# A change to a kernel

A Trainium2 kernel in raw Bass for eight cores. Each change is traced through the code before it is run; then its result is given, and at the end why.

## The inputs

From the reference program:

~~~python
kernel_name = 'mk_macaron_d2_jaxref_1024_849f6d'
~~~

The reference program's inputs, by name, type and shape, before any split over the cores:

~~~text
L0_attn_x: float32 [16, 2048, 1024]
L0_attn_wq: float32 [1024, 1024]
L0_attn_wk: float32 [1024, 1024]
L0_attn_wv: float32 [1024, 1024]
L0_attn_w1: float32 [4096, 1024]
L0_attn_b1: float32 [4096]
L0_attn_w2: float32 [1024, 4096]
L0_attn_b2: float32 [1024]
L0_attn_g1: float32 [1024]
L0_attn_be1: float32 [1024]
L0_attn_g2: float32 [1024]
L0_attn_be2: float32 [1024]
L0_ffn_w_up: float32 [4096, 1024]
L0_ffn_w_down: float32 [1024, 4096]
L1_attn_Wq: float32 [1024, 1024]
L1_attn_bq: float32 [1024]
L1_attn_Wk: float32 [1024, 1024]
L1_attn_bk: float32 [1024]
L1_attn_Wv: float32 [1024, 1024]
L1_attn_bv: float32 [1024]
L1_attn_Wo: float32 [1024, 1024]
L1_ffn_ln_gamma: float32 [1024]
L1_ffn_ln_beta: float32 [1024]
L1_ffn_fc1_q: int32 [1024, 4096]
L1_ffn_fc1_scales: float32 [8, 4096]
L1_ffn_fc1_bias: float32 [4096]
L1_ffn_fc2_q: int32 [4096, 1024]
L1_ffn_fc2_scales: float32 [32, 1024]
L1_ffn_fc2_bias: float32 [1024]
~~~

## The kernel

This version passes the check below. Parts that the changes do not touch are left out, as marked.

~~~python
import numpy as np
import ml_dtypes
import concourse.bass as bass
import concourse.mybir as mybir
from concourse.bass_utils import run_bass_kernel_spmd
F32 = mybir.dt.float32
BF16 = mybir.dt.bfloat16
I32 = mybir.dt.int32
ALU = mybir.AluOpType
ACTF = mybir.ActivationFunctionType
AXX = mybir.AxisListType.X
NCORES = 8
B, S, D, FF = 16, 2048, 1024, 4096
# ... lines 14 to 25 left out
    def one(self):
        self.n += 1
        return self.h
    def mark(self, *key):
        assert key not in self.at, key
        self.at[key] = self.n
    def after(self, *key):
        return self.h, (1 if self.old is None else self.old[key])
class Ring:
# ... lines 35 to 43 left out
    def take(self, *key):
        s = self.i % len(self.h)
        self.i += 1
        self.n[s] += 16
        self.at[key] = (s, self.n[s])
        return self.h[s]
    def mark(self, *key):
        self.at[key] = tuple(self.n)
    def after(self, *key):
        s, v = (0, 16) if self.old is None else self.old[key]
        return self.h[s], v
    def all_after(self, *key):
        n = (16,) * len(self.h) if self.old is None else self.old[key]
        return [(h, v) for h, v in zip(self.h, n) if v > 0]
class Banks:
# ... lines 59 to 63 left out
    def ends(self, width):
        if width == 2 and self.i % 2:
            self.i += 1
        return [f for f in self.freed[self.i % 4:self.i % 4 + width] if f is not None]
    def take(self, key, width, ev, *end):
        b = self.i % 4
        for j in range(width):
            self.freed[b + j] = (ev, end)
        self.i += width
        self.at[key] = b
        return self.buf[:, b * 512:(b + width) * 512]
# ... lines 75 to 77 left out
    def pair(self, *key):
        b = self.at[key]
        return self.buf[:, b * 512:min(b + 2, 4) * 512]
# ... lines 81 to 86 left out
V_BQ, V_BK, V_BV = 144, 152, 160
# ... lines 88 to 92 left out
KIND = {"F1": "l0", "I": "gb", "F3": "l0", "F4": "l1", "F6": "l1"}
UP = {"F1": "s_wup", "F3": "s_wup", "I": "s_w1", "F4": "s_fc1", "F6": "s_fc1"}
DN = {"F1": "s_wdn", "F3": "s_wdn", "I": "s_w2", "F4": "s_fc2", "F6": "s_fc2"}
# ... lines 96 to 102 stand in the diff
BOUNDARY = (4, 19)
def kind(n):
    return KIND[STG[n]]
# ... lines 106 to 110 left out
    for what, hf, p in (("k", 0, 15), ("v", 0, 21), ("k", 1, 27), ("v", 1, 33)):
# ... lines 112 to 161 left out
def pieces_at(n, i):
    out = []
    if i < 32:
        if i % 2 == 0:
            out.append((("up", n, i // 2), (n, i + 1)))
    else:
        hf, (g, tp) = (i - 32) // 16, DNORD[(i - 32) % 16]
        if tp == 0:
            out.append((("dn", n, hf * 8 + g), (n, 32 + hf * 16 + DNORD.index((g, 1)))))
# ... lines 171 to 174 left out
    if s is not None and s % 2 == 0:
        out.append((("wq", n, s // 2), (n, i + 1)))
    s = qk_at(n, i)
    if s is not None and s % 2 == 0:
        out.append((("qk", n, s // 2), (n, i + 1)))
# ... lines 180 to 187 left out
INDEX = {p: k for k, (p, _) in enumerate(PIECES)}
ENDS = {}
for _k, (_p, _end) in enumerate(PIECES):
    ENDS.setdefault(_end, []).append(_k)
NTERN = 32
def staged_at(n, i):
    out = []
    if q0_at(n, i) is not None:
        out.append(("ph", n, q0_at(n, i)))
    if qk_at(n, i) is not None:
        out.append(("qk", n, qk_at(n, i)))
    if vp_at(n, i):
        out.append(("vp", n, vp_at(n, i)[0] * 4 + vp_at(n, i)[1]))
    return out
STAGED = [s for n in range(NS) for i in range(PTS) for s in staged_at(n, i)]
STAGED_I = {s: k for k, s in enumerate(STAGED)}
# ... lines 204 to 210 left out
def units(R):
    b = key_blocks(R)
    return [b[u:u + 2] for u in range(0, len(b), 2)]
def nkeys(R):
    return sum(key_blocks(R))
def bottom(R):
    return R // 64 % 4 >= 2
NR = 512
def weigh(n, i):
    if kind(n) == "l1":
        return 0.65 if i < 32 else 1.0
    return 1.0 if 36 <= i <= 61 else 0.0
def av_at(k):
# ... lines 224 to 241 stand in the diff
    share = np.cumsum([w for _, w in points])
    at = np.searchsorted(share / share[-1], cost[:-1] / cost[-1] - 1e-9, side="left")
    for (what, _), a in zip(work, at):
        out.setdefault(points[min(int(a), len(points) - 1)][0], []).append(what)
def steps():
# ... lines 247 to 249 left out
          if (n == 30 and i >= 46) or 30 < n < 38 or (n == 38 and i < 15)]
    out = {}
    spread(events(0, 256), pa, out)
# ... lines 253 to 261 stand in the diff
         ("Wo_p", "s_Wo", 4)]
CAST = [(s, d, k, k == n - 1) for s, d, n in CASTS for k in range(n)]
CAST_AT = {}
for _k in range(len(CAST)):
    _q = 34 + 3 * _k if _k < 12 else \
        84 + 7 * (_k - 12) if _k < 44 else 11 * PTS + 32 + 8 * (_k - 44) + (16 if _k >= 56 else 0)
    CAST_AT.setdefault((_q // PTS, _q % PTS), []).append(_k)
# ... lines 269 to 273 left out
class Kern:
    def __init__(self, old):
        nc = self.nc = bass.Bass("TRN2", target_bir_lowering=False, dynamic_dma_scratch_size=4096)
        old = old or {}
        self.M = Ev(nc, "mm", old.get("M"))
        self.A = Ev(nc, "act", old.get("A"))
        self.V = Ev(nc, "dve", old.get("V"))
        self.P = Ev(nc, "pool", old.get("P"))
# ... lines 282 to 285 left out
        self.S = Ring(nc, "st", 8, old.get("S"))
# ... lines 287 to 302 left out
        dram("identb", (128, 128), BF16)
# ... lines 304 to 307 left out
        for n, shape, dt in (("s_wup", (16, 128, 2048), BF16), ("s_wdn", (16, 128, 2048), BF16),
# ... lines 309 to 314 left out
                             ("s_phq", (NT, 128, DC * TT), BF16), ("s_ao", (NT, 128, DC * TT), BF16),
# ... lines 316 to 323 left out
        self.identb = sb("identbT", 128, BF16)
# ... lines 325 to 334 left out
        self.main, self.side = Banks(self.pb), Banks(self.ps)
# ... lines 336 to 338 left out
    def new(self, name, cols, dtype):
        self.off = (self.off + 63) & ~63
        t = self.at(name, self.off, cols, dtype)
        self.off += cols * mybir.dt.size(dtype)
        return t
    def layouts(self):
        self.off = ht0 = (self.off + 63) & ~63
        self.ht = self.new("ht", FC * TT, BF16)
        self.x2t = self.new("x2t", DC * TT, BF16)
        self.off = x0 = (self.off + 63) & ~63
        self.xb = [self.new(f"xb{i}", 4 * D, F32) for i in range(2)]
        self.wring = [self.new(f"wr{i}", 2048, BF16) for i in range(RING)]
        self.off = xn0 = (self.off + 63) & ~63
        self.kb = self.new("kb", 2048, BF16)
        self.vb = self.new("vb", 4 * 516, BF16)
        self.xn = self.at("xn", xn0, 4 * D, BF16)
        self.off = zt = (self.off + 63) & ~63
        self.z = [self.new(f"z{i}", D, F32) for i in range(2)]
# ... lines 357 to 361 left out
        self.kvacc = self.new("kvacc", 1032, F32)
        self.kvbf = self.new("kvbf", 1032, BF16)
        self.junk = self.at("junk", kv0, 2048, BF16)
        self.off = spare = (self.off + 63) & ~63
        self.ex = [self.new(f"ex{i}", TT, F32) for i in range(2)]
        self.ev = [self.new(f"ev{i}", TT, BF16) for i in range(4)]
        self.spare = self.at("spare", spare, 2048, F32)
        self.off = b0 = (self.off + 63) & ~63
        self.bias = self.new("bias", D, F32)
        self.tm = self.at("tm", b0, 2048, BF16)
        self.ao = [self.new(f"ao{i}", 256, BF16) for i in range(2)]
        self.bnA = self.new("bnA", 48, F32)
        self.bnB = self.new("bnB", 48, F32)
        self.sA = self.new("sA", 64, F32)
# ... lines 376 to 382 stand in the diff
        self.x2a = self.new("x2a", DC * TT, BF16)
# ... lines 384 to 390 stand in the diff
        self.vp = [self.new(f"vp{i}", 2048, BF16) for i in range(2)]
        self.qi = [self.at(f"qi{i}", d0 + 20480 * i, 2048, I32) for i in range(2)]
        self.qs = [self.at(f"qs{i}", d0 + 20480 * i + 8192, 2048, F32) for i in range(2)]
# ... lines 394 to 397 left out
        self.raw = [self.at(f"raw{i}", o, 2048, F32) for i, o in enumerate(offs)]
    def x(self, n, tc, lo=0, hi=D):
        return self.xb[n % 2][:, tc * D + lo:tc * D + hi]
    def ring(self, i):
        return self.main if i < 32 else self.side
    def turner(self, R, u):
        return self.A if ("t", R, u) in TURNED_BY_SCALAR else self.V
    def bank(self, *key):
        return (self.main if key in self.main.at else self.side).of(*key)
    def vec(self, col):
        return self.vecs[:, col:col + 1]
# ... lines 409 to 414 left out
def tensor_total(e, K, w):
    e.wait_ge(*K.V.after("abssum", w))
    wait_banks(e, K.side)
    bank = K.side.take(("total", w), 1, K.V, "thr", w)
    e.matmul(bank[:, 0:1], K.ones[:, :], K.thr[:, 4 + w:5 + w], start=True, stop=True
             ).then_inc(K.M.one(), 1)
    K.M.mark("total", w)
# ... lines 422 to 427 left out
def tensor_up(e, K, n, f):
# ... lines 429 to 435 left out
    bank = K.main.take(("up", n, f), 1, K.A, "act", n, f)
# ... lines 437 to 469 left out
def tensor_ss(e, K, n):
    e.wait_ge(*sums(K, n).after("hs", n, FC - 1))
    wait_banks(e, K.side)
    bank = K.side.take(("ss", n), 1, K.V, "ss", n)
# ... lines 474 to 478 left out
def tensor_tr(e, K, ring, what, v, c):
    if c == 0:
        e.wait_ge(*K.V.after("ap", what, v, 3))
    wait_banks(e, ring)
    bank = ring.take(("tr", what, v, c), 1, K.A, "x2", what, v, c)
# ... lines 484 to 489 left out
def tensor_kv(e, K, n, what, hf, i4):
# ... lines 491 to 496 left out
    wait_banks(e, K.side)
    bank = K.side.take(("kv", n, what, hf, i4), 1, K.V if what == "k" else K.A,
                       "kv", n, what, hf, i4)
# ... lines 500 to 508 left out
def tensor_kvm(e, K, ring, n, hf, j):
# ... lines 510 to 513 left out
    wait_banks(e, ring)
    bank = ring.take(("kvm", n, hf, j), 1, K.V, "kvm", n, hf, j)
# ... lines 516 to 524 left out
def tensor_q0(e, K, n, h):
# ... lines 526 to 529 left out
    wait_banks(e, K.side)
    bank = K.side.take(("q0", n, h), 1, K.V, "q0", n, h)
# ... lines 532 to 539 left out
def tensor_msg(e, K, v, tc, j):
# ... lines 541 to 543 left out
    wait_banks(e, K.side)
    bank = K.side.take(("msg", v, tc, j), 1, K.V, "msg", v, tc, j)
# ... lines 546 to 551 left out
def tensor_qk(e, K, ring, n, j):
# ... lines 553 to 558 left out
    wait_banks(e, ring)
    bank = ring.take(("qk", n, j), 1, K.A if j < 8 else K.V, "qk", n, j)
# ... lines 561 to 568 left out
def tensor_vp(e, K, n, hf, i4):
# ... lines 570 to 574 left out
    wait_banks(e, K.side)
    bank = K.side.take(("vp", n, u), 1, K.A, "vp", n, u)
# ... lines 577 to 585 left out
def tensor_wo(e, K, ring, v, hf, tc):
# ... lines 587 to 592 left out
    wait_banks(e, ring)
    bank = ring.take(("wo", v, hf, tc), 1, K.V, "wo", v, hf, tc)
# ... lines 595 to 603 left out
def tensor_scores(e, K, R, u):
    p, qc, h = R // 8, R % 8 // 2, R % 2
    kp, qp = K.kp[p % 2], K.qp[p % 2]
    if R % 8 == 0 and u == 0:
        for name in ("ka", "qa", "qb"):
            e.wait_ge(*K.L.after(name, p))
# ... lines 610 to 616 stand in the diff
        lo, k0 = b * 64, h * 1024 + u * 512
        i = e.matmul(bank[:, b * 512:b * 512 + w], qp[lo:lo + 64, q], kp[lo:lo + 64, k0:k0 + w],
                     start=True, stop=not diag)
        if diag:
            i = e.matmul(bank[:, b * 512 + w - 128:b * 512 + w], K.identb[:, :], K.maskn[:, :],
                         start=False, stop=True)
# ... lines 623 to 634 stand in the diff
    a, b = (4 * g + h) % 6, (4 * g + 2 + h) % 6
    return min(a, b), max(a, b), a > b
def tensor_av(e, K, ring, g):
    p, R = g // 2, 4 * g
    for r in range(R, R + 4):
        for u in range(len(units(r))):
# ... lines 641 to 647 stand in the diff
        for h in range(2):
            lo, hi, turned = av_rows(g, h)
            w = vp[:, c * 128 + h * 64:c * 128 + (h + 1) * 64]
# ... lines 651 to 654 left out
                             start=(c == 0), stop=(c == n1 - 1))
            else:
                b, o = (lo, 0) if turned else (hi, 128)
# ... lines 658 to 663 stand in the diff
    if i < 32:
        tensor_up(e, K, n, i)
    else:
# ... lines 667 to 671 left out
    for what in STEPS.get((n, i), []):
        if what[0] == "s":
            tensor_scores(e, K, *what[1:])
        if what[0] == "t":
            tensor_turn(e, K, K.ring(i), *what[1:])
        if what[0] == "av":
            tensor_av(e, K, K.ring(i), what[1])
    if post_of(n) and i in POST_TR:
        tensor_tr(e, K, K.ring(i), "post", n, POST_TR.index(i))
    if kv_at(n, i):
        tensor_kv(e, K, n, *kv_at(n, i))
    if kvm_at(n, i):
        tensor_kvm(e, K, K.ring(i), n, *kvm_at(n, i))
    if q0_at(n, i) is not None:
        tensor_q0(e, K, n, q0_at(n, i))
    if qk_at(n, i) is not None:
        tensor_qk(e, K, K.ring(i), n, qk_at(n, i))
    if vp_at(n, i):
        tensor_vp(e, K, n, *vp_at(n, i))
    if wo_at(n, i):
        tensor_wo(e, K, K.ring(i), n + 1, *wo_at(n, i))
    if msg_at(n, i):
        tensor_msg(e, K, n + 1, *msg_at(n, i))
    if n + 1 < NS and i in PRE[n + 1].tr:
        tensor_tr(e, K, K.ring(i), "pre", n + 1, PRE[n + 1].tr.index(i))
    K.M.mark("pt", n, i)
def tensor_program(e, K):
    for h, v in K.Q.all_after("const"):
        e.wait_ge(h, v)
    for c in range(8):
        tensor_tr(e, K, K.side, "pre", 0, c)
# ... lines 703 to 707 left out
for _k in range(RING, NTERN):
    _n, _i = PIECES[_k - RING][1]
    TERN_AT.setdefault(max(_i + 1, 32 if _k >= 16 else 0), []).append(_k)
def own(e, ev):
    e.wait_ge(ev.h, ev.n)
def vector_abssum(e, K, w):
    e.wait_ge(*K.A.after("abs", w, 15))
    e.tensor_reduce(K.thr[:, 4 + w:5 + w], K.thr[:, 8:24], AXX, ALU.add).then_inc(K.V.one(), 1)
    K.V.mark("abssum", w)
def vector_thr(e, K, w):
    bank, nel = K.side.of("total", w), FF * D
    e.wait_ge(*K.M.after("total", w))
    e.tensor_scalar(K.thr[:, 2 * w:2 * w + 1], bank[:, 0:1], 0.5 / nel, None, ALU.mult
                    ).then_inc(K.V.one(), 1)
    e.tensor_scalar(K.thr[:, 2 * w + 1:2 * w + 2], bank[:, 0:1], -0.5 / nel, None, ALU.mult
                    ).then_inc(K.V.one(), 1)
    K.V.mark("thr", w)
def vector_tern(e, K, k):
# ... lines 726 to 731 left out
    own(e, K.V)
    e.tensor_scalar(K.tm[:, :], raw[:, :], K.thr[:, 2 * w + 1:2 * w + 2], None, ALU.is_lt
                    ).then_inc(K.V.one(), 1)
    own(e, K.V)
    e.scalar_tensor_tensor(K.wring[k % RING][:, :], raw[:, :], K.thr[:, 2 * w:2 * w + 1],
                           K.tm[:, :], ALU.is_gt, ALU.subtract).then_inc(K.V.one(), 1)
    K.V.mark("tern", k)
def vector_h(e, K, n, f):
# ... lines 740 to 742 left out
    e.scalar_tensor_tensor(K.ht[:, f * TT:(f + 1) * TT], K.th[f % 2][:, :], 1.0,
                           K.uu[f % 2][:, :], ALU.add, ALU.mult).then_inc(K.V.one(), 1)
# ... lines 745 to 751 left out
def gpsimd_hs(e, K, n, f):
    e.wait_ge(*K.A.after("sq", n, f))
    if f:
        own(e, K.P)
        e.tensor_tensor(K.hs[:, :], K.hs[:, :], K.hsq[f % 2][:, :], ALU.add).then_inc(K.P.one(), 1)
# ... lines 757 to 762 left out
def vector_rms(e, K, n):
    e.wait_ge(*K.P.after("rms", n))
# ... lines 765 to 767 left out
    e.reciprocal(K.sh[:, 12:16], K.sh[:, 8:12]).then_inc(K.V.one(), 1)
def vector_dn(e, K, n, hf, tc):
    x = K.x(n, tc, hf * 512, (hf + 1) * 512)
    bank = K.main.of("dn", n, hf, tc)
    e.wait_ge(*K.M.after("dn", n, hf, tc // 2))
    if kind(n) != "l0" and hf == 0:
        e.wait_ge(*K.P.after("xb", n, tc))
# ... lines 775 to 777 left out
    else:
        by = K.sh[:, 12 + tc:13 + tc] if kind(n) == "l0" else 0.125
        e.scalar_tensor_tensor(x, bank, by, x, ALU.mult, ALU.add).then_inc(K.V.one(), 1)
# ... lines 781 to 784 left out
def vector_var(e, K, bn, s, both):
# ... lines 786 to 792 left out
    e.tensor_scalar(w0, var, 0.0, 1e-5, ALU.max, ALU.add).then_inc(K.V.one(), 1)
    if both:
        e.tensor_scalar(w1, var, 0.0, 1.00001, ALU.max, ALU.mult).then_inc(K.V.one(), 1)
        own(e, K.V)
        e.tensor_scalar(w1, w1, 1e-10, None, ALU.add).then_inc(K.V.one(), 1)
    else:
        e.tensor_scalar(w1, var, 1e-30, None, ALU.max).then_inc(K.V.one(), 1)
def vector_fin(e, K, v):
    s = K.sA
    e.wait_ge(*K.P.after("pw", "pre", v))
    if kind(v) == "l0":
# ... lines 804 to 806 left out
        e.reciprocal(s[:, 28:32], s[:, 24:28]).then_inc(K.V.one(), 1)
        return
    mean = s[:, 0:8].rearrange("q (a b) -> q a b", b=2)[:, :, 0:1]
    e.tensor_scalar(s[:, 32:36], s[:, 16:20], 0.5, 1.0, ALU.mult, ALU.add).then_inc(K.V.one(), 1)
# ... lines 811 to 814 left out
    e.tensor_scalar(s[:, 36:40], s[:, 36:40], 0.5, None, ALU.mult).then_inc(K.V.one(), 1)
# ... lines 816 to 825 left out
def vector_ap(e, K, what, v, tc):
# ... lines 827 to 830 left out
    if tc == 0:
        if what == "post":
            e.wait_ge(*K.M.after("tr", "pre", v, 7))
            e.wait_ge(*K.P.after("pw", "post", v))
# ... lines 835 to 840 left out
    e.tensor_scalar(K.xn[:, tc * D:(tc + 1) * D], x, s[:, 2 * tc:2 * tc + 1],
                    s[:, r + tc:r + tc + 1], ALU.subtract, ALU.mult).then_inc(K.V.one(), 1)
    K.V.mark("ap", what, v, tc)
def vector_xp(e, K, v, tc):
    if tc == 0:
        own(e, K.V)
    e.tensor_scalar(K.x(v, tc), K.x(v, tc), K.sA[:, 32 + tc:33 + tc], K.sA[:, 36 + tc:37 + tc],
                    ALU.mult, ALU.subtract).then_inc(K.V.one(), 1)
# ... lines 849 to 861 left out
def vector_k(e, K, n, hf, chunks):
    for i4 in chunks:
# ... lines 864 to 869 left out
        e.scalar_tensor_tensor(K.kb[:, i4 * 512:(i4 + 1) * 512], K.side.of("kv", n, "k", hf, i4),
                               0.0, ex, ALU.max, ALU.add).then_inc(K.V.one(), 1)
# ... lines 872 to 879 left out
    acc, bank = K.kvacc[:, o:o + 258], K.bank("kvm", n, hf, j)[:, 0:258]
# ... lines 881 to 893 left out
def wait_staged(e, K, s):
    k = STAGED_I[s]
    if k >= 4:
        for key in store_keys(STAGED[k - 4]):
            e.wait_ge(*K.S.after(*key))
# ... lines 899 to 907 left out
def vector_z0(e, K, v, tc):
# ... lines 909 to 913 left out
    if tc >= 2:
        e.wait_ge(*K.P.after("xz", v, tc - 2))
    elif kind(v - 1) == "gb":
        e.wait_ge(*K.P.after("xz", v - 1, tc + 2))
    own(e, K.V)
    e.tensor_scalar(K.z[tc % 2][:, :], K.x(v, tc), m[:, tc:tc + 1], m[:, 4 + tc:5 + tc],
                    ALU.subtract, ALU.mult).then_inc(K.V.one(), 1)
def vector_msg(e, K, v, tc, j):
    bank = K.side.of("msg", v, tc, j)
# ... lines 923 to 926 left out
    own(e, K.V)
    e.tensor_scalar(s.rearrange("q (a b) -> q a b", b=1),
                    bank[:, 0:nh * 129].rearrange("q (a w) -> q a w", w=129)[:, :, 128:129],
                    1e-6, None, ALU.add).then_inc(K.V.one(), 1)
    own(e, K.V)
    e.reciprocal(s, s).then_inc(K.V.one(), 1)
    own(e, K.V)
    for m in range(nh):
        h = 3 * j + m
        e.scalar_tensor_tensor(z[:, h * 128:(h + 1) * 128], bank[:, m * 129:m * 129 + 128],
                               s[:, m:m + 1], z[:, h * 128:(h + 1) * 128], ALU.mult, ALU.add
# ... lines 938 to 941 left out
    own(e, K.V)
    for hf in range(2):
        vector_stat(e, K, K.bnA, z[:, hf * 512:(hf + 1) * 512], tc, hf)
    own(e, K.V)
    o = tc * 8
    e.bn_aggr(K.sz[:, o:o + 2], K.bnA[:, tc * 12:(tc + 1) * 12]).then_inc(K.V.one(), 1)
    own(e, K.V)
    e.tensor_scalar(K.sz[:, o + 2:o + 3], K.sz[:, o + 1:o + 2], 0.0, 1e-5, ALU.max, ALU.add
                    ).then_inc(K.V.one(), 1)
    K.V.mark("z", v, tc)
def vector_zap(e, K, v, tc):
# ... lines 953 to 958 left out
    e.wait_ge(*K.P.after("zp", v, tc))
    e.tensor_scalar(K.xn[:, tc * D:(tc + 1) * D], K.z[tc % 2][:, :], K.sz[:, o:o + 1],
                    K.sz[:, o + 3:o + 4], ALU.subtract, ALU.mult).then_inc(K.V.one(), 1)
    K.V.mark("ap", "pre", v, tc)
def vector_qk(e, K, n, j):
# ... lines 964 to 967 left out
    e.tensor_scalar(K.staged(("qk", n, j)), K.bank("qk", n, j), 1.0, K.vec(V_BK + j - 8),
                    ALU.mult, ALU.add).then_inc(K.V.one(), 1)
# ... lines 970 to 977 left out
def vector_deq(e, K, k):
    b = k % 2
    e.wait_ge(*K.L.after("qi", k))
    e.wait_ge(*K.L.after("qs", k))
    if k >= 2:
        e.wait_ge(*K.S.after("qo", k - 2))
# ... lines 984 to 1033 stand in the diff
def vector_turn(e, K, R, u):
    out, bank = turned(K, R, u)
    if R >= 6:
        e.wait_ge(*K.M.after("av", (R - 6) // 4))
    e.wait_ge(*K.M.after("t", R, u))
# ... lines 1039 to 1051 stand in the diff
        vector_dn(e, K, n - 1, 1, 3)
    if kind(n) == "l1" and 1 <= i <= 32:
        vector_h(e, K, n, i - 1)
# ... lines 1055 to 1070 left out
        vector_dn(e, K, n, hf, 2 * tp + 1)
    for what in STEPS.get((n, i), []):
        if what[0] == "s":
            vector_max(e, K, *what[1:])
        if what[0] == "row":
            vector_row(e, K, what[1])
        if what[0] == "t" and what not in TURNED_BY_SCALAR:
            vector_turn(e, K, *what[1:])
    if n + 1 < NS and post_of(n + 1) and 52 <= i < 56:
        own(e, K.V)
        vector_stat(e, K, K.bnB, K.x(n, i - 52, 0, 512), i - 52, 0)
    if n + 1 < NS and post_of(n + 1) and i == 63:
        own(e, K.V)
# ... lines 1084 to 1101 left out
    if q0_at(n, i) is not None:
        vector_q0(e, K, n, q0_at(n, i))
    if qk_at(n, i) is not None:
# ... lines 1105 to 1116 left out
    elif v < NS:
# ... lines 1118 to 1128 left out
def vector_program(e, K):
    V = K.V
    for h, v in K.Q.all_after("const"):
        e.wait_ge(h, v)
    q = K.vecs[:, V_BQ:V_BQ + 8]
    e.tensor_scalar(q, q, 0.125, None, ALU.mult).then_inc(V.one(), 1)
    e.tensor_scalar(K.vecs[:, V_HFC1B:V_HFC1B + 32], K.vecs[:, V_FC1B:V_FC1B + 32], 0.5, None,
                    ALU.mult).then_inc(V.one(), 1)
# ... lines 1137 to 1160 left out
def scalar_up(e, K, n, f):
    A, bank = K.A, K.main.of("up", n, f)
# ... lines 1163 to 1179 left out
    if kind(n) == "l0":
        e.activation(h, bank, ACTF.Gelu).then_inc(A.one(), 1)
    else:
        e.activation(h, bank, ACTF.Gelu, bias=K.vec(V_B1 + f)).then_inc(A.one(), 1)
    A.mark("act", n, f)
    A.mark("h", n, f)
    if kind(n) == "l0":
        if f >= 3:
            e.wait_ge(*sums(K, n).after("hs", n, f - 2))
        elif n:
            if f == 0 and kind(n - 1) == "l0":
                e.wait_ge(*K.M.after("ss", n - 1))
            if f == 0 and kind(n - 1) == "gb":
                e.wait_ge(*K.P.after("xz", n - 1, 3))
# ... lines 1194 to 1198 left out
        e.activation(b[:, :], h, ACTF.Square).then_inc(A.one(), 1)
        A.mark("sq", n, f)
def scalar_tr(e, K, what, v, c):
# ... lines 1202 to 1207 left out
    bank = K.bank("tr", what, v, c)
    if g is None:
        e.activation(out, bank, ACTF.Copy).then_inc(K.A.one(), 1)
    else:
        e.activation(out, bank, ACTF.Identity, scale=K.vec(g + c), bias=K.vec(g + 8 + c)
                     ).then_inc(K.A.one(), 1)
    K.A.mark("x2", what, v, c)
def scalar_k(e, K, n, hf, chunks):
    for i4 in chunks:
        if i4 >= 2:
            e.wait_ge(*K.V.after("kv", n, "k", hf, i4 - 2))
        elif hf:
            e.wait_ge(*K.V.after("kv", n, "k", 0, 2 + i4))
        elif post_of(n - 1) == "F1":
            e.wait_ge(*K.V.after("q0", n - 1, 6 + i4))
        e.wait_ge(*K.M.after("kv", n, "k", hf, i4))
        e.activation(K.ex[i4 % 2][:, :], K.side.of("kv", n, "k", hf, i4), ACTF.Exp
                     ).then_inc(K.A.one(), 1)
        K.A.mark("kex", n, hf, i4)
def scalar_v(e, K, n, hf, i4):
# ... lines 1228 to 1231 left out
    e.activation(K.vb[:, o:o + 516].rearrange("q (h w) -> q h w", h=4)[:, :, 0:128],
                 K.side.of("kv", n, "v", hf, i4).rearrange("q (h w) -> q h w", h=4), ACTF.Copy
                 ).then_inc(K.A.one(), 1)
    K.A.mark("kv", n, "v", hf, i4)
def scalar_q0(e, K, n, h):
# ... lines 1237 to 1241 left out
    e.activation(K.ex[h % 2][:, :], K.side.of("q0", n, h), ACTF.Exp).then_inc(K.A.one(), 1)
    K.A.mark("qex", n, h)
def scalar_qk(e, K, n, j):
# ... lines 1245 to 1248 left out
    e.activation(K.staged(("qk", n, j)), K.bank("qk", n, j), ACTF.Identity, scale=0.125,
                 bias=K.vec(V_BQ + j)).then_inc(K.A.one(), 1)
    K.A.mark("qk", n, j)
def scalar_vp(e, K, n, hf, i4):
    s = ("vp", n, hf * 4 + i4)
    wait_staged(e, K, s)
    e.wait_ge(*K.M.after(*s))
# ... lines 1256 to 1293 stand in the diff
for _j, _i in zip(range(12, 16), (6, 13, 20, 28)):
    ABS_AT.setdefault(_i, []).append(_j)
def scalar_point(e, K, n, i):
    if i < 32:
        scalar_up(e, K, n, i)
    if n == 0:
        for j in ABS_AT.get(i, []):
            scalar_abs(e, K, 1, j)
# ... lines 1302 to 1313 stand in the diff
        scalar_k(e, K, n, *kexp_at(n, i))
    s = kv_at(n, i)
    if s and s[0] == "v":
        scalar_v(e, K, n, s[1], s[2])
    if q0_at(n, i) is not None:
        scalar_q0(e, K, n, q0_at(n, i))
    if qk_at(n, i) is not None:
# ... lines 1321 to 1325 left out
def scalar_program(e, K):
    for h, v in K.Q.all_after("const"):
# ... lines 1328 to 1339 left out
def gpsimd_pw(e, K, what, v):
# ... lines 1341 to 1343 left out
    e.tensor_tensor(s[:, 16:24], s[:, 8:16], K.expo[:, x:x + 8], ALU.pow).then_inc(K.P.one(), 1)
    K.P.mark("pw", what, v)
def gpsimd_rms(e, K, n):
    e.wait_ge(*K.V.after("ss", n))
    e.tensor_tensor(K.sh[:, 4:8], K.sh[:, 0:4], K.expo[:, 0:4], ALU.pow).then_inc(K.P.one(), 1)
    K.P.mark("rms", n)
def gpsimd_z(e, K, v, tc):
    o = tc * 8
    e.wait_ge(*K.V.after("z", v, tc))
    e.tensor_tensor(K.sz[:, o + 3:o + 4], K.sz[:, o + 2:o + 3], K.expo[:, 8:9], ALU.pow
                    ).then_inc(K.P.one(), 1)
    K.P.mark("zp", v, tc)
    x = K.x(v, tc)
    e.tensor_tensor(x, x, K.z[tc % 2][:, :], ALU.add).then_inc(K.P.one(), 1)
    K.P.mark("xz", v, tc)
    if tc == 0:
        e.wait_ge(*K.L.after("bias", "b2", v > 9))
    own(e, K.P)
    e.tensor_tensor(x, x, K.bias[:, :], ALU.add).then_inc(K.P.one(), 1)
    K.P.mark("xb", v, tc)
def gpsimd_xb(e, K, v, tc):
    x = K.x(v, tc)
    if tc == 0:
        e.wait_ge(*K.P.after("bias", v > 19))
    e.wait_ge(*K.V.after("xp", v, tc))
    e.tensor_tensor(x, x, K.bias[:, :], ALU.add).then_inc(K.P.one(), 1)
    K.P.mark("xb", v, tc)
def gpsimd_bias(e, K, n, name):
# ... lines 1372 to 1375 left out
    e.dma_start(out=K.bias[:, :], in_=K.ap[name][:, :]).then_inc(K.L.take("bias", name, n > 12), 16)
    if name == "fc2b":
        e.wait_ge(*K.L.after("bias", name, n > 12))
        e.tensor_scalar(K.bias[:, :], K.bias[:, :], 0.25, None, ALU.mult).then_inc(K.P.one(), 1)
        K.P.mark("bias", n > 12)
        own(e, K.P)
def gpsimd_cast(e, K, k):
    src, dst, j, last = CAST[k]
    e.wait_ge(*K.C.slot())
    e.dma_start(out=K.ap[dst][j, :, :], in_=K.ap[src][j, :, :]).then_inc(K.C.take("cast", k), 16)
    if last:
        K.C.mark(dst)
def gpsimd_deq_load(e, K, k):
    b, j = k % 2, k % 16
    src, scale = (("fc1_p", "fc1s_p"), ("fc2_p", "fc2s_p"))[k // 16]
    if k >= 2:
        e.wait_ge(*K.V.after("deq", k - 2))
    e.wait_ge(*K.L.slot())
    e.dma_start(out=K.qi[b][:, :], in_=K.ap[src][j, :, :]).then_inc(K.L.take("qi", k), 16)
    e.wait_ge(*K.L.slot())
    e.dma_start(out=K.qs[b][:, :], in_=K.ap[scale][j, :, :]).then_inc(K.L.take("qs", k), 16)
def gpsimd_deq(e, K, k):
    e.wait_ge(*K.V.after("deq", k))
    e.wait_ge(*K.S.slot())
    e.dma_start(out=K.ap[("s_fc1", "s_fc2")[k // 16]][k % 16, :, :], in_=K.qo[k % 2][:, :]
                ).then_inc(K.S.take("qo", k), 16)
    if k + 2 < 32:
        gpsimd_deq_load(e, K, k + 2)
    if k == 15:
        K.S.mark("deq1")
    if k == 31:
        K.S.mark("deq")
def gpsimd_ph(e, K, n, h):
    e.wait_ge(*K.V.after("q0", n, h))
    e.wait_ge(*K.S.slot())
    e.dma_start(out=K.ap["s_phq"][TILE[n - 1], :, h * TT:(h + 1) * TT], in_=K.staged(("ph", n, h))
                ).then_inc(K.S.take("ph", n, h, 0), 16)
def gpsimd_qk(e, K, n, j):
    ev, r, t = K.staged(("qk", n, j)), j % 8, TILE[n - 1]
    e.wait_ge(*(K.A if j < 8 else K.V).after("qk", n, j))
    if j < 8:
        e.wait_ge(*K.S.slot())
        e.dma_start(out=K.ap["s_q"][t, 2 * r:2 * r + 2, :, :].rearrange("h d w -> (h d) w"), in_=ev
                    ).then_inc(K.S.take("qk", n, j, 0), 16)
        return
    lo = (t % 2) * 64
    for hh in range(2):
        e.wait_ge(*K.S.slot())
        e.dma_start(out=K.ap["s_k"][t // 4, 2 * r + hh, lo:lo + 64, t % 4 // 2, :],
                    in_=ev[hh * 64:(hh + 1) * 64, :]).then_inc(K.S.take("qk", n, j, hh), 16)
def gpsimd_vp(e, K, n, hf, i4):
# ... lines 1427 to 1429 left out
    e.wait_ge(*K.S.slot())
    e.dma_start(out=K.ap["s_v"][t // 4, hf * 4:hf * 4 + 4, :, c * 128:(c + 1) * 128]
                .rearrange("p q w -> q p w"),
                in_=K.staged(s).rearrange("q (p w) -> q p w", p=4)).then_inc(K.S.take(*s, 0), 16)
    if hf == 1 and i4 == 3:
        K.S.mark("qkv", t)
def gpsimd_kq_load(e, K, p):
    t = p // 8
    if p % 8 == 0:
        for h, v in K.S.all_after("qkv", (1, 1, 2, 3, 5, 5, 6, 7)[t]):
            e.wait_ge(h, v)
    if p >= 2:
        e.wait_ge(*K.M.after("s", 8 * p - 9, len(units(8 * p - 9)) - 1))
# ... lines 1443 to 1445 left out
    e.dma_start(out=kp[:, :].rearrange("q (h b w) -> q h b w", h=2, b=2)[:, :, 0:nb, :],
                in_=K.ap["s_k"][t // 4, p % 8 * 2:p % 8 * 2 + 2, :, 0:nb, :]
                .rearrange("h q b w -> q h b w")).then_inc(K.L.take("ka", p), 16)
    for half, name in enumerate(("qa", "qb")):
        e.wait_ge(*K.L.slot())
        e.dma_start(out=qp[half * 64:(half + 1) * 64, :].rearrange("d (h w) -> d h w", h=2),
                    in_=K.ap["s_q"][t, p % 8 * 2:p % 8 * 2 + 2, :, :].rearrange("h d w -> d h w")
                    ).then_inc(K.L.take(name, p), 16)
def gpsimd_v_load(e, K, p):
    t = p // 8
    nch = 8 if t % 4 <= 1 else (t % 4 + 1) * 4
    if p >= 2:
        e.wait_ge(*K.M.after("av", 2 * p - 3))
    e.wait_ge(*K.L.slot())
    e.dma_start(out=K.vp[p % 2][:, 0:nch * 128], in_=K.ap["s_v"][t // 4, p % 8, :, 0:nch * 128]
                ).then_inc(K.L.take("va", p), 16)
# ... lines 1462 to 1471 stand in the diff
    p = k // 8 + 1
    if k % 8 == 1 and p < NR // 8 and p != 32:
        gpsimd_kq_load(e, K, p)
    if k % 8 == 6 and p < NR // 8 and p != 32:
        gpsimd_v_load(e, K, p)
def gpsimd_point(e, K, n, i):
# ... lines 1478 to 1488 left out
    elif v < NS:
# ... lines 1490 to 1505 left out
    if q0_at(n, i) is not None:
        gpsimd_ph(e, K, n, q0_at(n, i))
    if qk_at(n, i) is not None:
# ... lines 1509 to 1514 left out
    if (n, i) == (15, 44):
        for h, v in K.S.all_after("deq"):
            e.wait_ge(h, v)
        gpsimd_kq_load(e, K, 0)
        gpsimd_v_load(e, K, 0)
# ... lines 1520 to 1527 stand in the diff
    gpsimd_pw(e, K, "pre", 0)
    for n in range(NS):
        for i in range(PTS):
# ... lines 1531 to 1534 left out
def sync_piece(e, K, k):
    piece = PIECES[k][0]
    what, n = piece[0], piece[1]
# ... lines 1538 to 1540 left out
    if piece in FIRST_CAST:
        for h, v in K.C.all_after(FIRST_CAST[piece]):
# ... lines 1543 to 1545 left out
    if piece in (("up", 13, 0), ("dn", 13, 0)):
        for h, v in K.S.all_after("deq1" if what == "up" else "deq"):
# ... lines 1548 to 1550 left out
    elif what == "dn":
        src = K.ap[DN[STG[n]]][piece[2], :, :]
    elif what == "kv":
        src = K.ap["s_wk" if piece[2] == "k" else "s_wv"][piece[3] * 2 + piece[4], :, :]
    elif what in ("vp", "wo"):
        src = K.ap["s_Wv" if what == "vp" else "s_Wo"][piece[2] * 2 + piece[3], :, :]
    elif what == "wq":
# ... lines 1558 to 1561 left out
    e.dma_start(out=K.wring[k % RING][:, :], in_=src).then_inc(K.W.take(*piece), 16)
def sync_tern(e, K, k):
    e.wait_ge(*K.V.after("tern", k))
    e.wait_ge(*K.O.slot())
    e.dma_start(out=K.ap[("s_wup", "s_wdn")[k // 16]][k % 16, :, :], in_=K.wring[k % RING][:, :]
                ).then_inc(K.O.take("tern", k), 16)
def sync_raw(e, K, w, j):
# ... lines 1569 to 1573 left out
    elif w:
# ... lines 1575 to 1578 left out
    e.dma_start(out=dst[:, :], in_=K.ap[("wup_p", "wdn_p")[w]][j, :, :]).then_inc(K.Q.take(*key), 16)
def sync_raw2(e, K, j):
    e.wait_ge(*K.V.after("tern", 16 + j - 10))
    e.wait_ge(*K.Q.slot())
    e.dma_start(out=K.raw_dn(j)[:, :], in_=K.ap["wdn_p"][j, :, :]).then_inc(K.Q.take("raw2", j), 16)
def sync_x(e, K, v):
# ... lines 1585 to 1598 left out
    e.dma_start(out=K.xb[v % 2][:, :].rearrange("q (a f) -> q a f", a=4),
                in_=K.ap[src][t, :, :, :].rearrange("a q f -> q a f")).then_inc(K.X.take("x", v), 16)
def sync_y(e, K, n, tc):
    e.wait_ge(*K.V.after("dn", n, 1, tc))
    e.wait_ge(*K.Y.slot())
    e.dma_start(out=K.ap["y" if STG[n] == "F6" else "s_x"][TILE[n], tc, :, :], in_=K.x(n, tc)
                ).then_inc(K.Y.take("y", n, tc), 16)
def sync_phq(e, K, v):
    u = SLOT_OF["F1", TILE[v]] + 1
    for h in range(8):
        e.wait_ge(*K.S.after("ph", u, h, 0))
# ... lines 1610 to 1614 left out
    e.dma_start(out=K.phq[:, :], in_=K.ap["s_phq"][TILE[v], :, :]).then_inc(K.X.take("phq", v), 16)
def sync_aoin(e, K, v):
# ... lines 1617 to 1621 left out
    e.dma_start(out=K.aoin[:, :], in_=K.ap["s_ao"][t, :, :]).then_inc(K.X.take("aoin", v), 16)
# ... lines 1623 to 1647 left out
def sync_program(e, K):
    Q = K.Q
    dst = {"ones": K.ones, "expo": K.expo, "identb": K.identb, "maskn": K.maskn, "vecs": K.vecs}
    for name in CONSTS:
        e.wait_ge(*Q.slot())
        e.dma_start(out=dst[name][:, :], in_=K.ap[name][:, :]).then_inc(Q.take(name), 16)
# ... lines 1654 to 1672 left out
    K = Kern(old)
# ... lines 1674 to 1691 left out
    K = emit(None)
# ... lines 1693 to 1753 left out
~~~

## The check

Each version is built for the chip and then run in the instruction-level simulator with its race detector on. The run must end, and the outputs must be finite and agree with the reference within bounds. A version can fail by a data race, a semaphore race, a deadlock, NaN or inf, wrong values, a read of memory that it has not written, or a refusal by the build. The simulator fills memory that was never written with NaN and refuses most reads of bytes that still belong to an earlier tile.

## Change 1, to the kernel above

~~~diff
--- before.py
+++ after.py
@@ -96,7 +96,7 @@
 NS = len(STG)
 PTS = 64
 RING = 6
-PRING = 6
+PRING = 4
 DNORD = [(0, 0), (1, 0), (2, 0), (0, 1), (1, 1), (2, 1), (3, 0), (3, 1),
          (4, 0), (4, 1), (5, 0), (5, 1), (6, 0), (7, 0), (6, 1), (7, 1)]
 SLOT_OF = {(s, t): n for n, (s, t) in enumerate(zip(STG, TILE))}
@@ -224,18 +224,21 @@
     g = (k - 8) // 4
     return g if k >= 8 and k % 4 == 0 and g < NR // 4 else None
 def settled_at(k):
-    return [j for j in sorted({k // 2 - 1, (k - 3) // 2})
-            if 0 <= j < NR // 2 and 2 * j + (3 if bottom(2 * j) else 2) == k]
+    g = (k - 6) // 4
+    return g if k >= 6 and k % 4 == 2 and g < NR // 4 else None
+def out_at(k):
+    g = (k - 9) // 4
+    return g if k >= 9 and k % 4 == 1 and g < NR // 4 else None
 def events(lo, hi):
     out = []
     for k in range(lo, hi):
         if k < NR:
             out += [(("s", k, u), 0.4 + sum(w) / 1024) for u, w in enumerate(units(k))]
         out.append((("row", k), 0.0))
-        for j in settled_at(k - 1):
-            out += [(("t", R, u), 0.6) for R in (2 * j, 2 * j + 1) for u in range(len(units(R)))]
         if av_at(k) is not None:
             out.append((("av", av_at(k)), 0.8))
+        if 0 <= k - 2 < NR:
+            out += [(("t", k - 2, u), 0.6) for u in range(len(units(k - 2)))]
     return out
 def spread(work, points, out):
     cost = np.cumsum([0.0] + [c for _, c in work])
@@ -253,9 +256,8 @@
     spread(events(256, NR + 12), pb, out)
     return out
 STEPS = steps()
-def differ_at(k):
-    j = k // 2 - 1
-    return j if k % 2 == 0 and 0 <= j < NR // 2 and bottom(2 * j) else None
+UNITS = [(R, u) for R in range(NR) for u in range(len(units(R)))]
+UNIT = {ru: k for k, ru in enumerate(UNITS)}
 TURNED_BY_SCALAR = set()
 CASTS = [("wk_p", "s_wk", 4), ("wv_p", "s_wv", 4), ("wq_p", "s_wq", 4), ("w1_p", "s_w1", 16),
          ("w2_p", "s_w2", 16), ("Wq_p", "s_Wq", 4), ("Wk_p", "s_Wk", 4), ("Wv_p", "s_Wv", 4),
@@ -376,7 +378,9 @@
         self.sB = self.new("sB", 64, F32)
         self.sz = self.new("sz", 64, F32)
         self.sh = self.new("sh", 16, F32)
-        self.sm = self.new("sm", 96, F32)
+        self.sm = self.new("sm", 40, F32)
+        self.rb = self.new("rb", 16, BF16)
+        self.tmp = self.new("tmp", 256, F32)
         self.thr = self.new("thr", 24, F32)
         self.off = (self.off + 63) & ~63
         at0 = self.off
@@ -384,7 +388,8 @@
         self.phq = self.new("phq", DC * TT, BF16)
         self.aoin = self.phq
         d0 = self.off
-        self.p = [self.new(f"p{i}", 2048, BF16) for i in range(PRING)]
+        self.p = [self.new(f"p{i}", 1024, BF16) for i in range(PRING)]
+        self.su = [self.new(f"su{i}", 1024, F32) for i in range(PRING)]
         self.pt = self.new("pt", 6 * 2048, BF16)
         self.kp = [self.new(f"kp{i}", 2048, BF16) for i in range(2)]
         self.qp = [self.new(f"qp{i}", 1024, BF16) for i in range(2)]
@@ -610,7 +615,7 @@
     q = slice(h * 512 + qc * 128, h * 512 + (qc + 1) * 128)
     blocks = units(R)[u]
     wait_banks(e, K.side, len(blocks))
-    bank = K.side.take(("s", R, u), len(blocks), K.A, "exp", R, u)
+    bank = K.side.take(("s", R, u), len(blocks), K.V, "nm", R, u)
     last = u == len(units(R)) - 1
     for b, w in enumerate(blocks):
         diag = bottom(R) and last and b == len(blocks) - 1
@@ -623,12 +628,12 @@
     i.then_inc(K.M.one(), 1)
     K.M.mark("s", R, u)
 def tensor_turn(e, K, ring, R, u):
-    e.wait_ge(*K.V.after("nrm", R))
+    e.wait_ge(*K.A.after("exp", R, u))
     wait_banks(e, ring)
     bank = ring.take(("t", R, u), 1, K.turner(R, u), "t", R, u).bitcast(BF16)
     for c in range(sum(units(R)[u]) // 128):
-        o = u * 1024 + c * 128
-        i = e.transpose(bank[:, c * 128:(c + 1) * 128], K.p[R % PRING][:, o:o + 128], K.identb[:, :])
+        i = e.transpose(bank[:, c * 128:(c + 1) * 128],
+                        K.p[UNIT[R, u] % PRING][:, c * 128:(c + 1) * 128], K.identb[:, :])
     i.then_inc(K.M.one(), 1)
     K.M.mark("t", R, u)
 def av_rows(g, h):
@@ -641,7 +646,7 @@
             e.wait_ge(*K.turner(r, u).after("t", r, u))
     e.wait_ge(*K.L.after("va", p))
     wait_banks(e, ring)
-    bank = ring.take(("av", g), 1, K.A, "ao", g)
+    bank = ring.take(("av", g), 1, K.V, "ao", g)
     n0, n1 = nkeys(R) // 128, nkeys(R + 2) // 128
     vp = K.vp[p % 2]
     for c in range(n1):
@@ -658,6 +663,15 @@
                 i = e.matmul(bank[h * 64:(h + 1) * 64, o:o + 128], w,
                              K.pt[:, b * 2048 + c * 128:b * 2048 + (c + 1) * 128],
                              start=False, stop=(c == n1 - 1))
+    e.wait_ge(*K.V.after("rc", g))
+    for q in range(2):
+        o = 256 + (1 - q if av_rows(g, 0)[2] else q) * 128
+        for part in range(2):
+            for h in range(2):
+                c = g % 2 * 8 + part * 4 + 2 * q + h
+                i = e.matmul(bank[h * 64:(h + 1) * 64, o:o + 128],
+                             K.rb[:, c:c + 1].broadcast_to([128, 64]), K.identb[:, :],
+                             start=(part == 0), stop=(part == 1))
     i.then_inc(K.M.one(), 1)
     K.M.mark("av", g)
 def tensor_point(e, K, n, i):
@@ -984,50 +998,47 @@
     e.scalar_tensor_tensor(K.qo[b][:, :], K.qi[b][:, :], -128.0, K.qs[b][:, :], ALU.add, ALU.mult
                            ).then_inc(K.V.one(), 1)
     K.V.mark("deq", k)
-NM, LS, MN, DF, FX, FL, SM, RC, FR = 0, 8, 16, 18, 22, 26, 30, 32, 34
+NM, LS, TS, RC = 0, 12, 28, 32
 def vector_max(e, K, R, u):
-    c = NM + R // 2 % 2 * 4 + u * 2 + R % 2
+    k, w, c = UNIT[R, u], sum(units(R)[u]), NM + R % 4 * 3
+    if k >= PRING:
+        e.wait_ge(*K.A.after("exp", *UNITS[k - PRING]))
+    if k == 0:
+        for h, v in K.S.all_after("deq"):
+            e.wait_ge(h, v)
     e.wait_ge(*K.M.after("s", R, u))
-    e.tensor_reduce(K.sm[:, c:c + 1], K.side.pair("s", R, u)[:, 0:sum(units(R)[u])], AXX, ALU.max,
-                    negate=True).then_inc(K.V.one(), 1)
+    e.tensor_scalar(K.su[k % PRING][:, 0:w], K.side.pair("s", R, u)[:, 0:w], -1.0, 3.0e38,
+                    ALU.mult, ALU.min, accum_out=K.sm[:, c + u:c + u + 1]).then_inc(K.V.one(), 1)
     K.V.mark("nm", R, u)
-def vector_diff(e, K, j):
-    s, c = K.sm, NM + j % 2 * 4
-    own(e, K.V)
-    e.tensor_tensor(s[:, MN:MN + 2], s[:, c:c + 2], s[:, c + 2:c + 4], ALU.min
+    if u:
+        own(e, K.V)
+        e.tensor_tensor(K.sm[:, c + 2:c + 3], K.sm[:, c:c + 1], K.sm[:, c + 1:c + 2], ALU.min
+                        ).then_inc(K.V.one(), 1)
+        K.V.mark("mn", R)
+def vector_settle(e, K, g):
+    s, rb, R = K.sm, K.rb, 4 * g + 3
+    e.wait_ge(*K.A.after("exp", R, len(units(R)) - 1))
+    two = s[:, LS + g % 2 * 8:LS + g % 2 * 8 + 8].rearrange("p (r u) -> p r u", u=2)
+    total = two[:, :, 0]
+    if bottom(R):
+        total = s[:, TS:TS + 4]
+        e.tensor_tensor(total, two[:, :, 0], two[:, :, 1], ALU.add).then_inc(K.V.one(), 1)
+        own(e, K.V)
+    e.reciprocal(s[:, RC:RC + 4], total).then_inc(K.V.one(), 1)
+    own(e, K.V)
+    if g >= 2:
+        e.wait_ge(*K.M.after("av", g - 2))
+    c = g % 2 * 8
+    e.tensor_copy(rb[:, c:c + 4], s[:, RC:RC + 4]).then_inc(K.V.one(), 1)
+    own(e, K.V)
+    e.tensor_tensor(rb[:, c + 4:c + 8], s[:, RC:RC + 4], rb[:, c:c + 4], ALU.subtract
                     ).then_inc(K.V.one(), 1)
-    own(e, K.V)
-    for u in range(2):
-        e.tensor_tensor(s[:, DF + 2 * u:DF + 2 * u + 2], s[:, MN:MN + 2],
-                        s[:, c + 2 * u:c + 2 * u + 2], ALU.subtract).then_inc(K.V.one(), 1)
-    K.V.mark("df", j)
-def vector_settle(e, K, j):
-    s, c, R = K.sm, LS + j % 2 * 4, 2 * j + 1
-    e.wait_ge(*K.A.after("exp", R, len(units(R)) - 1))
-    if not bottom(R):
-        e.reciprocal(s[:, RC:RC + 2], s[:, c:c + 2]).then_inc(K.V.one(), 1)
-        K.V.mark("rc", j)
-        return
-    e.wait_ge(*K.A.after("fx", j))
-    e.tensor_tensor(s[:, FL:FL + 4], s[:, FX:FX + 4], s[:, c:c + 4], ALU.mult
+    K.V.mark("rc", g)
+def vector_ao(e, K, g):
+    e.wait_ge(*K.A.after("rb", g))
+    e.tensor_tensor(K.tmp[:, :], K.bank("av", g)[:, 0:256], K.tmp[:, :], ALU.mult
                     ).then_inc(K.V.one(), 1)
-    own(e, K.V)
-    e.tensor_tensor(s[:, SM:SM + 2], s[:, FL:FL + 2], s[:, FL + 2:FL + 4], ALU.add
-                    ).then_inc(K.V.one(), 1)
-    own(e, K.V)
-    e.reciprocal(s[:, RC:RC + 2], s[:, SM:SM + 2]).then_inc(K.V.one(), 1)
-    own(e, K.V)
-    for u in range(2):
-        e.tensor_tensor(s[:, FR + 2 * u:FR + 2 * u + 2], s[:, FX + 2 * u:FX + 2 * u + 2],
-                        s[:, RC:RC + 2], ALU.mult).then_inc(K.V.one(), 1)
-    K.V.mark("rc", j)
-def vector_norm(e, K, R):
-    p = K.p[R % PRING]
-    by = FR if bottom(R) else RC
-    for u, blocks in enumerate(units(R)):
-        w, c = p[:, u * 1024:u * 1024 + sum(blocks)], by + u * 2 + R % 2
-        e.tensor_scalar(w, w, K.sm[:, c:c + 1], None, ALU.mult).then_inc(K.V.one(), 1)
-    K.V.mark("nrm", R)
+    K.V.mark("ao", g)
 def turned(K, R, u):
     w, o = sum(units(R)[u]), R % 6 * 2048 + u * 1024
     return K.pt[:, o:o + w], K.bank("t", R, u).bitcast(BF16)[:, 0:w]
@@ -1039,13 +1050,10 @@
     e.tensor_copy(out, bank).then_inc(K.V.one(), 1)
     K.V.mark("t", R, u)
 def vector_row(e, K, k):
-    if differ_at(k) is not None:
-        vector_diff(e, K, differ_at(k))
-    for j in settled_at(k):
-        vector_settle(e, K, j)
-        own(e, K.V)
-        vector_norm(e, K, 2 * j)
-        vector_norm(e, K, 2 * j + 1)
+    if settled_at(k) is not None:
+        vector_settle(e, K, settled_at(k))
+    if out_at(k) is not None:
+        vector_ao(e, K, out_at(k))
 def vector_point(e, K, n, i):
     if i == 0 and n:
         vector_dn(e, K, n - 1, 1, 2)
@@ -1256,38 +1264,25 @@
     e.activation(K.staged(s), K.side.of(*s), ACTF.Copy).then_inc(K.A.one(), 1)
     K.A.mark(*s)
 def scalar_exp(e, K, R, u):
-    j, w = R // 2, sum(units(R)[u])
-    c = j % 2 * 4 + u * 2 + R % 2
+    k, w, c = UNIT[R, u], sum(units(R)[u]), NM + R % 4 * 3 + (2 if bottom(R) else 0)
+    b = LS + R % 8 * 2 + u
     if R == 0:
         for h, v in K.S.all_after("deq"):
             e.wait_ge(h, v)
-    if R >= PRING and u == 0:
-        e.wait_ge(*K.M.after("t", R - PRING, len(units(R - PRING)) - 1))
-    if j >= 2 and R % 2 == 0 and u == 0:
-        e.wait_ge(*K.V.after("rc", j - 2))
-    e.wait_ge(*K.V.after("nm", R, u))
-    e.activation(K.p[R % PRING][:, u * 1024:u * 1024 + w], K.side.pair("s", R, u)[:, 0:w], ACTF.Exp,
-                 bias=K.sm[:, NM + c:NM + c + 1], accum_out=K.sm[:, LS + c:LS + c + 1]
-                 ).then_inc(K.A.one(), 1)
+    if k >= PRING:
+        e.wait_ge(*K.M.after("t", *UNITS[k - PRING]))
+    if R >= 8 and R % 4 == 0 and u == 0:
+        e.wait_ge(*K.V.after("rc", R // 4 - 2))
+    e.wait_ge(*(K.V.after("mn", R) if bottom(R) else K.V.after("nm", R, 0)))
+    e.activation(K.p[k % PRING][:, 0:w], K.su[k % PRING][:, 0:w], ACTF.Exp, scale=-1.0,
+                 bias=K.sm[:, c:c + 1], accum_out=K.sm[:, b:b + 1]).then_inc(K.A.one(), 1)
     K.A.mark("exp", R, u)
-def scalar_fx(e, K, j):
-    e.wait_ge(*K.V.after("df", j))
-    e.activation(K.sm[:, FX:FX + 4], K.sm[:, DF:DF + 4], ACTF.Exp).then_inc(K.A.one(), 1)
-    K.A.mark("fx", j)
-def scalar_ao(e, K, g):
-    p = g // 2 % 8
-    out, bank = K.ao[g % 2], K.bank("av", g)
+def scalar_rb(e, K, g):
     e.wait_ge(*K.M.after("av", g))
-    if g >= 2:
-        e.wait_ge(*K.S.after("ao", g - 2))
-    if av_rows(g, 0)[2]:
-        for q in range(2):
-            e.activation(out[:, q * 128:(q + 1) * 128], bank[:, (1 - q) * 128:(2 - q) * 128],
-                         ACTF.Identity, bias=K.vec(V_BV + p)).then_inc(K.A.one(), 1)
-    else:
-        e.activation(out[:, :], bank[:, 0:256], ACTF.Identity, bias=K.vec(V_BV + p)
-                     ).then_inc(K.A.one(), 1)
-    K.A.mark("ao", g)
+    if g >= 1:
+        e.wait_ge(*K.P.after("ao", g - 1))
+    e.activation(K.tmp[:, :], K.bank("av", g)[:, 256:512], ACTF.Copy).then_inc(K.A.one(), 1)
+    K.A.mark("rb", g)
 ABS_AT = {}
 for _j in range(12):
     ABS_AT.setdefault(max(4, 2 * _j + 5), []).append(_j)
@@ -1302,12 +1297,11 @@
         if i == 31:
             K.A.mark("abs", 1, 15)
     for what in STEPS.get((n, i), []):
-        if what[0] == "s":
-            scalar_exp(e, K, *what[1:])
+        if what[0] == "s" and what[2] == len(units(what[1])) - 1:
+            for u in range(what[2] + 1):
+                scalar_exp(e, K, what[1], u)
         if what[0] == "av":
-            scalar_ao(e, K, what[1])
-        if what[0] == "row" and differ_at(what[1]) is not None:
-            scalar_fx(e, K, differ_at(what[1]))
+            scalar_rb(e, K, what[1])
     if post_of(n) and i in POST_TR:
         scalar_tr(e, K, "post", n, POST_TR.index(i))
     if kexp_at(n, i):
@@ -1462,10 +1456,20 @@
 def gpsimd_ao(e, K, g):
     p, half = g // 2, g % 2
     o = p % 8 * TT + half * 256
-    e.wait_ge(*K.A.after("ao", g))
+    out, b = K.ao[g % 2], K.vec(V_BV + p % 8)
+    if g >= 2:
+        e.wait_ge(*K.S.after("ao", g - 2))
+    e.wait_ge(*K.V.after("ao", g))
+    if av_rows(g, 0)[2]:
+        for q in range(2):
+            e.tensor_scalar(out[:, q * 128:(q + 1) * 128], K.tmp[:, (1 - q) * 128:(2 - q) * 128], b,
+                            None, ALU.add).then_inc(K.P.one(), 1)
+    else:
+        e.tensor_scalar(out[:, :], K.tmp[:, :], b, None, ALU.add).then_inc(K.P.one(), 1)
+    K.P.mark("ao", g)
+    own(e, K.P)
     e.wait_ge(*K.S.slot())
-    e.dma_start(out=K.ap["s_ao"][p // 8, :, o:o + 256], in_=K.ao[g % 2][:, :]
-                ).then_inc(K.S.take("ao", g), 16)
+    e.dma_start(out=K.ap["s_ao"][p // 8, :, o:o + 256], in_=out[:, :]).then_inc(K.S.take("ao", g), 16)
     if g % 16 == 15:
         K.S.mark("aot", p // 8)
 def gpsimd_row(e, K, k):
@@ -1520,8 +1524,8 @@
     for what in STEPS.get((n, i), []):
         if what[0] == "row":
             gpsimd_row(e, K, what[1])
-        if what[0] == "av":
-            gpsimd_ao(e, K, what[1])
+            if out_at(what[1]) is not None:
+                gpsimd_ao(e, K, out_at(what[1]))
 def gpsimd_program(e, K):
     for h, v in K.Q.all_after("const"):
         e.wait_ge(h, v)
~~~

### Trace

1. Hunks in order.
 - `PRING` goes 6 to 4.
 - `settled_at` works per group of 4 rows at k=4g+6; `out_at` is new at k=4g+9.
 - `events` now puts `t(k-2,u)` after `av`.
 - `UNITS`/`UNIT` number the (row, unit) pairs.
 - `sm` shrinks to 40 columns; `rb`, `tmp` and `su` are new; `p` becomes 4 × 1024 bf16.
 - The score bank is freed by `K.V "nm"`.
 - `tensor_turn` waits on `exp`.
 - The av bank is freed by `K.V "ao"`, and reciprocals go into its columns 256:512.
 - Vector gets `vector_max` with `accum_out`, `vector_settle` and `vector_ao`; `diff` and `norm` go.
 - Scalar gets a new `scalar_exp` and `scalar_rb`; `fx` and `ao` go.
 - `gpsimd_ao` adds the bias and stores at `out_at`.

2. Space. Old `p` is 6·4096 = 24576 bytes. New `p` plus `su` is 4·2048 + 4·4096 = 24576, the same. `sm` falls from 384 to 160, and `rb` (32) and `tmp` (1024) are added, so growth is about 832 bytes before padding. The total cannot be formed because layout lines are left out. `su` and `p` overlay the dequantising buffers `qi`/`qs`. `vector_max` at k=0 waits `all_after("deq")`, and so does `scalar_exp` at R=0, which closes the overlay.

3. Columns of `sm`. NM is 0..11 (R%4·3 + u, or +2). LS is 12 + R%8·2 + u = 12..27, TS is 28..31, RC is 32..35. All lie inside 40. Can NM of row R be overwritten while `exp(R-4)` reads it? `e.wait_ge(*K.A.after("exp", *UNITS[k - PRING]))` gives row R-4 with one unit per row and row R-2 with two. Row R-4 is covered in both regimes and in the mixed rows at a change, since `exp` increments follow the FIFO Scalar queue.

4. LS reuse. R=8 reuses the columns of R=0. `scalar_exp` at R≥8, R%4==0 waits `rc` of R//4-2, which is g=0 at R=8. At the last group, R=508 waits `rc` 125. That settle sits at k=506, earlier in Vector order. No cycle.

5. `p` and `su` rings. `exp` k waits `t(UNITS[k-4])`. For a two-unit row this is t(R-2,u), placed after `s(R,1)` on Tensor and needing only `exp(R-2,u)`. Nothing is circular. `su` slot k%4 is rewritten only after `exp` k-4.

6. Reciprocal matmuls. Out[i,j] = sum over p of rb[p,c]·I[p,j] = rb[j,c], a row broadcast over 64 partitions. Column c = g%2·8 + part·4 + 2q + h matches R%4 = 2q+h. Does `start=(part == 0)` damage the attention sums at columns 0:256? The Trainium skill's PSUM page says `first_mm` clears bits, not data, over the bank and quadrants; the sums are already complete, so they survive. The part 1 matmuls then add onto bits that part 0 set. The values are sound. The turned order also agrees: `1 - q` in Tensor and in `gpsimd_ao`.

7. `tmp` chain. `scalar_rb` g waits `av` g and P `ao` g-1. `vector_ao` waits `rb` g. Its inputs are one PSUM and one SBUF tensor, which is legal. `gpsimd_ao` reads SBUF only, waits V `ao`, then does `own` before the store. The data order is complete.

8. `pt` slots, R%6. `vector_turn` R waits `av (R-6)//4`. Row 6 waits av 0, and `t(6)` follows av 0 in events k=8. Row 10 needs av 1, and `t(10)` follows it at k=12. The order holds.

9. Lifetime of the av bank. `bank = ring.take(("av", g), 1, K.V, "ao", g)`: the bank is free only after `vector_ao`, which Vector issues at `row` k+1 where av stands in events k. The old code freed it by Scalar's `ao` at the same `av` event. In Vector order, `row(k+1)` comes after every `vector_max(k+1,u)`, and each of those waits `K.M.after("s", R, u)`. What must Tensor take between av and `s(k+1)`? The events give `t(k-2,0..)` and then `s(k+1,0..)`.

10. Single-unit rows with the ring on `side` (i ≥ 32). Take k=8 with two score blocks: s(8) takes banks 0-1, av 0 takes 2, t(6) takes 3, s(9) takes 0-1. Bank 2 is not needed, so row 9 is reached and frees it. These rows close.

11. Two-unit rows. `bottom(R)` starts at R=128. `vector_settle` sums two units for them. `units` slices `b[u:u + 2]`, so the first unit has exactly two blocks. Run a middle k with av on `side`: s(k,0) takes 0-1, s(k,1) takes 2-3, av takes 0, t(k-2,0) takes 1, t(k-2,1) takes 2. For s(k+1,0), `if width == 2 and self.i % 2` skips to the next even index, giving banks 0-1, and bank 0 is the av bank. If s(k,1) has one block instead: s takes 0-1 and 2, av 3, turns 0 and 1, s(k+1,0) takes 2-3, and again av's bank is hit. In general 1+1+1+2 = 5 takes exceed 4 banks.

12. The circle. `wait_banks(e, K.side, len(blocks))` makes Tensor hold `s(k+1,0)` until V `ao` g. The body of `wait_banks` is left out, but `ends` returns that event. Vector reaches `vector_ao` g only after `vector_max(k+1,0)`, which waits M `s(k+1,0)`. Tensor waits for Vector and Vector for Tensor. Timing cannot break this, since both are fixed program orders.

13. Does such a placement occur? For i ≥ 32, `ring` returns `side`; `weigh` gives l1 points there 1.0, and gb points only 36..61. Rows 128..255 hold 32 groups, spread in order over such points, so many av, turn and score triples fall wholly on `side`. Other users of `side` between them can bring the wrap sooner. On `main` (i < 32) av, two turns and two further `tensor_up` takes reach the same bank, so that half is exposed too wherever the points between are that many.

14. Ranking. Steps 3 to 8 close, and the new numerics look right. The bank held across `row(k+1)` forms a cycle on any schedule once two-unit rows meet the side ring. The space total stays unknown but grows little. The forecast is a stall of Tensor and Vector among rows 128..255, before outputs are complete.

Verdict before the run: it deadlocks (chance of passing: 6 in 100).

### Result

The version deadlocked.

~~~text
DeadlockException: Deadlock detected!
simulate(): machine quiescent with 5 timeline(s) still parked — deadlock:
  Core 0: PE waits for DVE, DVE waits for PE.
  Core 0: PE is stuck at I-12740 (EventSemaphore, just before kernel.py:623): dve (Sem102) is 1565 and must be >= 1567. DVE I-49656 (TensorScalarPtr, kernel.py:1010) would add 1, but comes 1 instruction after I-49655, where DVE is stuck; 4373 more instructions would add to it.
  Core 0: DVE is stuck at I-49655 (EventSemaphore, just before kernel.py:1010): mm (Sem100) is 1472 and must be >= 1473. PE I-12742 (Matmult, kernel.py:623) would add 1, but comes 2 instructions after I-12740, where PE is stuck; 3793 more instructions would add to it.
  Core 0: SP is stuck at I-75969 (EventSemaphore, just before kernel.py:1566): mm (Sem100) is 1472 and must be >= 1478. PE I-12742 (Matmult, kernel.py:623) would add 1, but comes 2 instructions after I-12740, where PE is stuck; 3793 more instructions would add to it.
  Core 0: ACT is stuck at I-63315 (EventSemaphore, just before kernel.py:1277): dve (Sem102) is 1565 and must be >= 1566. DVE I-49656 (TensorScalarPtr, kernel.py:1010) would add 1, but comes 1 instruction after I-49655, where DVE is stuck; 4373 more instructions would add to it.
  Core 0: PL is stuck at I-71241 (EventSemaphore, just before kernel.py:1468): dve (Sem102) is 1565 and must be >= 1567. DVE I-49656 (TensorScalarPtr, kernel.py:1010) would add 1, but comes 1 instruction after I-49655, where DVE is stuck; 4373 more instructions would add to it.
~~~

## Trying a fix

Step 12 found it. PE, before line 623, needs dve 1567, which is `vector_ao`; DVE, before 1010, needs mm 1473 from that line 623. ACT's 1566 is `nm` of a single-unit row, so step 10's layout likely had extra side takes. Scalar must free the bank.

~~~diff
--- before.py
+++ after.py
@@ -647,5 +647,5 @@
     e.wait_ge(*K.L.after("va", p))
     wait_banks(e, ring)
-    bank = ring.take(("av", g), 1, K.V, "ao", g)
+    bank = ring.take(("av", g), 1, K.A, "rb", g)
     n0, n1 = nkeys(R) // 128, nkeys(R + 2) // 128
     vp = K.vp[p % 2]
@@ -1037,5 +1037,5 @@
 def vector_ao(e, K, g):
     e.wait_ge(*K.A.after("rb", g))
-    e.tensor_tensor(K.tmp[:, :], K.bank("av", g)[:, 0:256], K.tmp[:, :], ALU.mult
+    e.tensor_tensor(K.tmp[:, :], K.ao[g % 2][:, :], K.tmp[:, :], ALU.mult
                     ).then_inc(K.V.one(), 1)
     K.V.mark("ao", g)
@@ -1282,4 +1282,7 @@
     if g >= 1:
         e.wait_ge(*K.P.after("ao", g - 1))
+    if g >= 2:
+        e.wait_ge(*K.S.after("ao", g - 2))
+    e.activation(K.ao[g % 2][:, :], K.bank("av", g)[:, 0:256], ACTF.Copy).then_inc(K.A.one(), 1)
     e.activation(K.tmp[:, :], K.bank("av", g)[:, 256:512], ACTF.Copy).then_inc(K.A.one(), 1)
     K.A.mark("rb", g)
@@ -1298,7 +1301,9 @@
             K.A.mark("abs", 1, 15)
     for what in STEPS.get((n, i), []):
-        if what[0] == "s" and what[2] == len(units(what[1])) - 1:
-            for u in range(what[2] + 1):
-                scalar_exp(e, K, what[1], u)
+        if (what[0] == "t" or what[0] == "s" and what[1] < 2) and \
+                what[2] == len(units(what[1])) - 1:
+            R = what[1] + (2 if what[0] == "t" else 0)
+            for u in range(len(units(R)) if R < NR else 0):
+                scalar_exp(e, K, R, u)
         if what[0] == "av":
             scalar_rb(e, K, what[1])
~~~

`scalar_rb` copies sums and reciprocals at the av event, so the bank no longer waits for `vector_ao`. In two-unit rows `exp(k)` stood before `rb` and waited for `t(k-2)`, whose bank can be the av bank; it now follows the turns. No space is added, since the sums sit in `ao` as bf16, which costs one extra rounding. That rounding, the left-out schedules and the untested numerics of the change are the risks; a pass is more likely than not. Chance of passing: 77 in 100.

The patched version passed the check.

The pass confirms that `scalar_rb` can free av's bank and that the bf16 sums stay within bounds; the patched version was not run on a chip. It cures the fault, giving up fp32 sums and, from row 2, exp's place ahead of the k-2 turns in the step order. "Scalar must free the bank" is too strong: an earlier `vector_ao` would also free it. The extra `side` takes were a guess at left-out lines. No run tested the exp hunk alone.

## Why change 1 failed

An engine that releases a bank must reach that release without first waiting for work that its producer can issue only after getting the bank back. The rule follows from fixed program order on each engine and from `wait_banks`. Before the change, `scalar_ao` freed this bank at the av event itself, ahead of Scalar's work for the next row. The Trainium skill's hang page lists unsatisfiable semaphore waits among the usual causes of a hang, and its PSUM page says that VectorE's queue is strict FIFO, so a chip can be expected to hang too.

The trace in hindsight. Step 12 decided it, and the message shows its pair.

Step 10 is false: "These rows close". It counted scores, av and one turn; the stuck row is single-unit, and one further take on `side` makes the next two-wide score reach av's bank. Step 14 is false for the same reason: "a stall of Tensor and Vector among rows 128..255". Those rows are all `bottom`, and a `bottom` row's exp waits for "mn", which would come later than 1566. Step 11's bank runs recount correctly but are not what stopped.

Step 5 is false where it says that t(R-2,u) was "needing only `exp(R-2,u)`" and "Nothing is circular": `tensor_turn` also calls `wait_banks`, and the bank may be the one that `vector_ao` frees only after `scalar_rb`, which stands behind exp(R) on Scalar. Step 14's "Steps 3 to 8 close" falls with it. No run showed that second circle.

Step 12 leaned on the left-out `wait_banks`; the message confirms that wait. Step 13's exposure on `main` was not shown by a run. The space total that steps 2 and 14 left open is still not printed, but the build did not refuse the layout, and the patched version allocates no more.

To carry over. When a shared bank's release moves to another engine, check that this engine issues the release before any wait for work that the producer can issue only after it has the bank again, and count every user of the ring, not only the changed ones.
